# A change to a kernel

A Trainium2 kernel in raw Bass. Each change is traced through the code before it is run; then its result is given, and at the end why.

## The inputs

From the reference program:

~~~python
kernel_name = 'mk_conv_preact_d2_conv_nchw512_r4_cc65c7'
~~~

The reference program's inputs, by name, type and shape:

~~~text
x: float32 [32, 128, 16, 16]
L0_conv_grid1: float32 [128, 12]
L0_conv_base_w1: float32 [16, 128]
L0_conv_spline_w1: float32 [16, 128, 8]
L0_conv_scaler1: float32 [16, 128]
L0_conv_grid2: float32 [16, 12]
L0_conv_base_w2: float32 [128, 16]
L0_conv_spline_w2: float32 [128, 16, 8]
L0_conv_scaler2: float32 [128, 16]
L1_conv_w_pw1: float32 [256, 128]
L1_conv_w_pw2: float32 [128, 256]
L1_conv_star_scale: float32 [1]
L1_conv_star_bias: float32 [1]
L1_conv_rw_fc1_w: float32 [64, 128, 1, 1]
L1_conv_rw_fc1_b: float32 [64]
L1_conv_rw_conv_w: float32 [64, 64, 1, 1]
L1_conv_rw_conv_b: float32 [64]
L1_conv_rw_fc2_w: float32 [1024, 64, 1, 1]
L1_conv_rw_fc2_b: float32 [1024]
L1_conv_sp_fc1_w: float32 [64, 128, 3, 3]
L1_conv_sp_fc1_b: float32 [64]
L1_conv_sp_fc2_w: float32 [1024, 64, 3, 3]
L1_conv_sp_fc2_b: float32 [1024]
L1_conv_complex_weights: float32 [16, 9, 4, 2]
L1_conv_spatial_weights: float32 [16, 16, 4]
~~~

## The kernel

This version passes the check below. Parts that the changes do not touch are left out, as marked.

~~~python
from contextlib import ExitStack
import numpy as np
import concourse.bass as bass
from concourse import mybir
F32 = mybir.dt.float32
F16 = mybir.dt.float16
BF16 = mybir.dt.bfloat16
I32 = mybir.dt.int32
ALU = mybir.AluOpType
ACT = mybir.ActivationFunctionType
AX = mybir.AxisListType.X
P = 128
NB = 32
C = 128
SIDE = 16
HW = SIDE * SIDE
MED = 2 * C
NF = 4
HID = 64
TAPS = 9
KH = 16
KNOTS = 12
ORDER = 3
NK = KNOTS - 1 - ORDER
GROUP = 4
EPS = 1e-5
FMAX = 3.4028235e38
IT = 4
NIT = NB // IT
PAIRS = 5
GROUPS = 6
LEFT_PART = [0, 0, 0, 1, 1, 2]
RIGHT_PART = [0, 1, 2, 0, 1, 0]
BLOCK = 32
LOOP = 7
X_CHUNKS = 8
HALF = NB // 2
NPAIR = HALF // 2
def pair_tap(p):
    return min(2 * p, TAPS - 2)
def slots():
    inner = range(1, SIDE // 2)
    half = SIDE // 2
    found = [((0, 0), (0, half)), ((half, 0), (half, half))]
    for first in (0, 1):
        for ky in range(first, SIDE, 2):
            found += [((ky, kx), (ky, kx)) for kx in inner]
        for ky in range(first, half, 2):
            if ky:
                found += [((ky, kx), (ky, kx)) for kx in (0, half)]
    assert len(found) == P
    return found
# ... lines 53 to 59 left out
    inverse = np.zeros((2, 64, 2, P))
    sym = np.zeros((SIDE, fs, 2, 2, P))
    for n, (fa, fb) in enumerate(slots()):
        odd, col = divmod(n, 64)
# ... lines 64 to 81 left out
    def __init__(self, eng, sem):
        self.eng, self.sem, self.base, self.n = eng, sem, 0, 0
    def did(self, ins):
        ins.then_inc(self.sem, 1)
        self.n += 1
    def settle(self):
        self.eng.wait_ge(self.sem, self.base + self.n)
    def then(self, ins):
        self.did(ins)
        self.settle()
    def enter(self, start, i, per):
        self.base, self.n = start + i * per, 0
    def leave(self, start, rounds, per):
        assert self.n == per, self.n
        self.base, self.n = start + rounds * per, 0
EARLY = {"ident": P, "group": P, "apart": P, "grid1": KNOTS, "spline1": NK * KH, "base1": KH, "scaler1": KH}
KAN2 = {"grid2": KNOTS, "spline2": NK * C, "base2": C, "scaler2": C}
LATER = {"conv": TAPS * HID, "rw1": HID, "pw1": MED, "rwc": P, "pw2": MED, "logit_bias": 32, "hidden_bias": 3,
         "star": 2, "forward": 4 * 64, "inverse": 2 * P, "pixel_filters": 2 * NF}
SYM = {"sym": 4 * 2 * P, "filters": 2 * 2 * NF}
def columns(pack, name):
    lo = sum(list(pack.values())[:list(pack).index(name)])
    return slice(lo, lo + pack[name])
def build(nc, x, early, kan2, later, sym, branch_r, branch_s, out):
    ctx = ExitStack()
    with ctx:
        def sb(name, shape, dt=F32):
            return ctx.enter_context(nc.sbuf_tensor(name, shape, dt))
        def ps(name, shape, dt=F32):
            return ctx.enter_context(nc.psum_tensor(name, shape, dt))
        def sem(name):
            return ctx.enter_context(nc.semaphore(name))
        x_all = sb("x_all", [P, NB, HW])
# ... lines 115 to 119 left out
        def of(tensor, pack, name):
            return tensor[:, columns(pack, name)]
# ... lines 122 to 127 left out
        pw2_t = of(later_sb, LATER, "pw2").rearrange("m (t d) -> m t d", t=2)
# ... lines 129 to 131 left out
        inverse = of(later_sb, LATER, "inverse").rearrange("p (a s) -> p a s", a=2)
# ... lines 133 to 149 left out
        coef = sb("coef", [P, 4, NB])
# ... lines 151 to 171 left out
        z32 = sb("z32", [P, IT, HW])
# ... lines 173 to 185 left out
        f_res = sb("f_res", [P, 4, NF])
        f_part = sb("f_part", [P, 3, 4, NF], BF16)
        by_image = sb("by_image", [P, 2, MED])
        logit = sb("logit", [P, 32, NPAIR])[:, :, :]
        rt_res = sb("rt_res", [P, 32, NPAIR])[:, :, :]
        rt_cols = sb("rt_cols", [P, 2, 2, P, NPAIR], BF16)
        relu_v, sq_v = (sb(name, [P, 512])[:, :] for name in ("relu_v", "sq_v"))
        route = sb("route", [P, 2, P], BF16)
        eo, swt, qt = (sb(name, [P, 2, 256])[:, :, :] for name in ("eo", "swt", "qt"))
        xp = [sb(f"xp{n}", [P, 2, 256])[:, :, :] for n in range(2)]
        spec, t_re, t_im = (sb(name, [P, 2, 2, P]) for name in ("spec", "t_re", "t_im"))
        prod = sb("prod", [P, 2, 2, 2, 64])
        y_sb = sb("y_sb", [P, 2, C])
        folded = sb("folded", [P, 2, P])
        waves = sb("waves", [P, 2, P])
        bank = [ps(f"bank{n}", [P, 512])[:, :] for n in range(8)]
        mixed_slot = bank[4].rearrange("p (m a s) -> p m a s", m=2, a=2)
        mixed_pixel = bank[3].rearrange("p (m s) -> p m s", m=2)
        in_x = [sem(f"in_x{n}") for n in range(X_CHUNKS)]
        in_early, in_kan2, in_later, in_sym, in_branch = (sem(n) for n in (
            "in_early", "in_kan2", "in_later", "in_sym", "in_branch"))
        zeroed, const_set, kan_w_ready, inv_ready = (sem(n) for n in ("zeroed", "const_set", "kan_w_ready", "inv_ready"))
        rt_zeroed = sem("rt_zeroed")
        dve_step, pool_step = sem("dve_step"), sem("pool_step")
        max_cols, max_rows, max_diag, max_done, max_ready = (sem(n) for n in (
            "max_cols", "max_rows", "max_diag", "max_done", "max_ready"))
        scaled, split_hi, split_lo = sem("scaled"), sem("split_hi"), sem("split_lo")
        filt_done, filt_copied, filt_cols, filt_ready = (sem(n) for n in ("filt_done", "filt_copied", "filt_cols", "filt_ready"))
        stats_in, dist_ready, rel_ready, gm_in, gm_out, var_ready, std_ready, kan_in, kan_sig, kan_rhs, kan_done, coef_ready = (
            [sem(f"{name}{half}") for half in range(2)] for name in (
                "stats_in", "dist_ready", "rel_ready", "gm_in", "gm_out", "var_ready", "std_ready", "kan_in", "kan_sig",
                "kan_rhs", "kan_done", "coef_ready"))
        tables_set = sem("tables_set")
        logits_read, win_done = sem("logits_read"), sem("win_done")
        zh_ready, zl_ready = [sem(f"zh_ready{n}") for n in range(NIT)], sem("zl_ready")
        rw1_done, conv_done, rwc_done = sem("rw1_done"), sem("conv_done"), sem("rwc_done")
        r1_ready, s1_ready, r2_ready = sem("r1_ready"), sem("s1_ready"), sem("r2_ready")
        sums_ready, logits_done, copied, turned, soft_in, soft_exp = (sem(n) for n in (
            "sums_ready", "logits_done", "copied", "turned", "soft_in", "soft_exp"))
        rt_ready, rt_dup, rt_done, rt_out = sem("rt_ready"), sem("rt_dup"), sem("rt_done"), sem("rt_out")
        v_done, relu_ready, sq_ready, xp_ready, eo_ready = (sem(n) for n in (
            "v_done", "relu_ready", "sq_ready", "xp_ready", "eo_ready"))
        dft_done, xt_done, w_done, spec_ready, sw_ready = (sem(n) for n in (
            "dft_done", "xt_done", "w_done", "spec_ready", "sw_ready"))
        terms_ready, prod_ready, qt_ready, y_done, y_ready = (sem(n) for n in (
            "terms_ready", "prod_ready", "qt_ready", "y_done", "y_ready"))
        sp_done, sp_added, folded_done, folded_ready, waves_ready, fin_ready, stored = (sem(n) for n in (
            "sp_done", "sp_added", "folded_done", "folded_ready", "waves_ready", "fin_ready", "stored"))
        def one(ap, n):
            if isinstance(n, int):
                return ap[:, n]
            return ap[:, bass.ds(n, 1)].squeeze(1)
        def half_of(half):
            return slice(half * HALF, (half + 1) * HALF)
        def pixels(t):
            return t.rearrange("p k (h w) -> p k h w", w=SIDE)
        def of_part(half, part, last):
            rows = rt_cols[:, half].rearrange("p m (q g f) b -> p (m q) g (f b)", q=4, f=NF)
            first = LEFT_PART.index(part)
            return rows[:, :, first, :] if last is None else rows[:, :, first + 1:last + 1, :]
        kan_bank = [bank[6], bank[7]]
        gm_var, gm_dev, gm_mean, kan_hid, kan_out = ([b[:, n * HALF:(n + 1) * HALF] for b in kan_bank] for n in (0, 1, 2, 4, 6))
        block = ctx.enter_context(nc.Block())
        @block.sync
        def _(sp):
            k = NB // X_CHUNKS
            def load(n):
                sp.dma_start(x_all[:, n * k:(n + 1) * k, :],
                             x[n * k:(n + 1) * k].rearrange("b c h w -> c b (h w)")).then_inc(in_x[n], 16)
            sp.dma_start(early_sb[:, :], early).then_inc(in_early, 16)
            for n in range(X_CHUNKS // 2):
                load(n)
            sp.dma_start(later_sb[:, :], later).then_inc(in_later, 16)
            sp.dma_start(sym_all[:, :], sym).then_inc(in_sym, 16)
            for n in range(X_CHUNKS // 2, X_CHUNKS):
                load(n)
            sp.dma_start(rwf_t[:, :, :], branch_r.rearrange("i (f m) -> i f m", f=NF)).then_inc(in_branch, 16)
            sp.dma_start(sp_t[:, :, :, :], branch_s.rearrange("i (q f m) -> i q f m", q=PAIRS, f=NF)).then_inc(in_branch, 16)
            out_v = out.rearrange("b c h w -> c b (h w)")
            with sp.Fori(0, NB) as i:
                sp.wait_ge(fin_ready, i + 1)
                sp.dma_start(one(out_v, i), one(x_all, i)).then_inc(stored, 16)
            sp.wait_ge(stored, 16 * NB)
        @block.gpsimd
        def _(pool):
            steps = Steps(pool, pool_step)
            pool.memset(f_cols[:, :, :].rearrange("p a b -> p (a b)").bitcast(F32), 0.0).then_inc(zeroed, 1)
            pool.memset(win_p[:, :, :], 0.0).then_inc(zeroed, 1)
            pool.memset(r2_p[:, :], 0.0).then_inc(zeroed, 1)
            pool.memset(t_im[:, :, :, :], 0.0).then_inc(zeroed, 1)
            pool.wait_ge(in_kan2, 16)
            pool.wait_ge(inv_ready, 2)
            pool.tensor_tensor(kan2_t[:, 0:NK, :], kan2_t[:, 0:NK, :],
                               scaler2_sb.unsqueeze(1).broadcast_to([KH, NK, C]), ALU.mult).then_inc(kan_w_ready, 1)
            unused = rt_cols[:, :, :, :, :].rearrange("p h m (q g f) b -> p (h m q) (g f b)", q=4, f=NF)[:, :, GROUPS * NF * NPAIR:]
            pool.memset(unused, 0.0).then_inc(rt_zeroed, 1)
            def places(half, layer):
                n = (C, KH)[layer]
                images = half_of(half)
                pool.wait_ge(inv_ready, 2)
                pool.wait_ge(dist_ready[half], layer + 1)
                for k in range(1, ORDER + 1):
                    m = KNOTS - k
                    pool.tensor_tensor(k_rel[0:n, k - 1, 0:m, images], k_dist[0:n, 0:m, images],
                                       k_inv[0:n, layer, k - 1, 0:m].unsqueeze(2).broadcast_to([n, m, HALF]), ALU.mult).then_inc(rel_ready[half], 1)
            places(0, 0)
            places(0, 1)
            pool.wait_ge(kan_rhs[0], 3)
            pool.wait_ge(split_hi, 1)
            pool.tensor_tensor(split_l[:, :], split_src, split_h[:, :], ALU.subtract).then_inc(split_lo, 1)
            pool.wait_ge(coef_ready[0], 1)
            pool.wait_ge(filt_copied, 1)
# ... lines 298 to 304 left out
            for g in range(GROUPS):
                for branch in range(2):
                    sides = slice(2 * branch, 2 * branch + 2)
                    cells = f_cols[:, sides, :].rearrange("p n (j s g f) -> p n j s g f", j=2, s=2, f=NF)
                    pool.tensor_copy(cells[:, :, :, 1 - branch, g, :],
                                     f_part[:, RIGHT_PART[g], sides, :].unsqueeze(2).broadcast_to([P, 2, 2, NF])).then_inc(filt_cols, 1)
            places(1, 0)
            places(1, 1)
            def products(i):
                pool.wait_ge(terms_ready, 3 * i + 3)
                if not isinstance(i, int) or i >= 1:
                    pool.wait_ge(y_done, i)
                halved = [t[:, :, :, :].rearrange("p m a (o s) -> p m a o s", o=2) for t in (t_re, t_im)]
                pool.tensor_tensor(prod[:, :, :, 0, :], halved[0][:, :, 0], halved[1][:, :, 1], ALU.subtract).then_inc(prod_ready, 1)
                pool.tensor_tensor(prod[:, :, :, 1, :], halved[0][:, :, 1], halved[1][:, :, 0], ALU.add).then_inc(prod_ready, 1)
            def unfold(i, ahead=True):
                pool.wait_ge(folded_ready, 2 * i + 2)
                if ahead:
                    pool.wait_ge(eo_ready, 2 * i + 8)
                if not isinstance(i, int) or i >= 1:
                    pool.wait_ge(fin_ready, i)
                pool.tensor_tensor(waves[:, 0, :], folded[:, 0, :], folded[:, 1, :], ALU.add).then_inc(waves_ready, 1)
                pool.tensor_tensor(waves[:, 1, :], folded[:, 0, :], folded[:, 1, :], ALU.subtract).then_inc(waves_ready, 1)
                pool.wait_ge(waves_ready, 2 * i + 2)
                pool.wait_ge(sp_added, i + 1)
                pool.tensor_tensor(one(x_all, i), one(x_all, i), waves[:, :, :].rearrange("p u s -> p (u s)"), ALU.add).then_inc(fin_ready, 1)
            products(0)
            products(1)
            unfold(0)
            with pool.Fori(1, NB // 2 - 1) as j:
                for i in (2 * j, 2 * j + 1):
                    products(i)
                    unfold(i - 1)
            for i in (NB - 2, NB - 1):
                products(i)
                unfold(i - 1, False)
        @block.scalar
        def _(act):
            act.dma_start(kan2_sb[:, :], kan2).then_inc(in_kan2, 16)
            tables = Steps(act, tables_set)
            def ahead(function):
                tables.settle()
                tables.did(act.activation(scratch[:, :], eps[:, 0:1], function))
            act.wait_ge(const_set, 1)
            ahead(ACT.Sqrt)
            def deviation(half, n):
                act.wait_ge(const_set, 1)
                act.wait_ge(var_ready[half], n)
                act.activation(small[:, 0, half_of(half)], gm_var[half], ACT.Sqrt, bias=eps[:, 0:1]).then_inc(std_ready[half], 1)
            def sigmoid_sum(half, layer):
                n, sums = ((KH, kan_hid), (C, kan_out))[layer]
                act.wait_ge(kan_done[half], layer + 1)
                act.activation(k_in[0:n, 1, half_of(half)], sums[half][0:n, :], ACT.Sigmoid).then_inc(kan_sig[half], 1)
            def sigmoid_in(half, layer):
                n = (C, KH)[layer]
                act.wait_ge(kan_in[half], layer + 1)
                act.activation(k_in[0:n, 1, half_of(half)], k_in[0:n, 0, half_of(half)], ACT.Sigmoid).then_inc(kan_sig[half], 1)
            deviation(0, 1)
            sigmoid_in(0, 0)
            act.wait_ge(filt_done, 1)
            act.activation(f_res[:, 0:2, :], bank[5][:, 0:2 * NF].rearrange("p (a f) -> p a f", a=2), ACT.Identity).then_inc(filt_copied, 1)
            sigmoid_sum(0, 0)
            sigmoid_in(0, 1)
            act.wait_ge(max_ready, 1)
            for n, span in enumerate(spans):
                act.activation(later_sb[:, span], later_sb[:, span], ACT.Identity, scale=w_inv[:, n:n + 1]).then_inc(scaled, 1)
            act.wait_ge(scaled, 3)
            act.activation(split_h[:, :], split_src, ACT.Identity).then_inc(split_hi, 1)
            sigmoid_sum(0, 1)
            ahead(ACT.Sqrt)
            deviation(0, 2)
            def z_high(it, images=range(IT)):
                for k in images:
                    b = it * IT + k
                    act.activation(z_all[:, b, 0, :], x_all[:, b, :], ACT.Identity,
                                   bias=coef[:, 3, b:b + 1], scale=coef[:, 2, b:b + 1]).then_inc(zh_ready[it], 1)
            def route_hidden(it):
                act.wait_ge(rw1_done, it + 1)
                if it >= 1:
                    act.wait_ge(rwc_done, it)
                act.activation(r1[:, :], bank[2 + it % 2], ACT.Relu, bias=bias_col[:, 1:2], scale=w_max[:, 1:2]).then_inc(r1_ready, 1)
            def conv_hidden(it):
                act.wait_ge(conv_done, it + 1)
                for j in range(2):
                    act.activation(s_all[:, it, j].rearrange("p h w -> p (h w)"), bank[it % 2][:, j * HW:(j + 1) * HW], ACT.Relu,
                                   bias=bias_col[:, 0:1], scale=w_max[:, 0:1], accum_out=win[:, 1, 1, it, j:j + 1]).then_inc(s1_ready, 1)
            def second_hidden(it):
                act.wait_ge(rwc_done, it + 1)
                if it >= 1:
                    act.wait_ge(r2_ready, 2 * it)
                for j in range(2):
                    act.activation(r2[:, j, :], bank[5 + it % 2][:, j * HW:(j + 1) * HW], ACT.Relu,
                                   bias=bias_col[:, 2:3], accum_out=r2_sum[:, it, j:j + 1]).then_inc(r2_ready, 1)
            act.wait_ge(coef_ready[0], 1)
            z_high(0, (0, 1))
# ... lines 400 to 405 left out
            act.wait_ge(filt_done, 2)
            act.activation(filters[:, :], bank[4].bitcast(BF16)[:, 0:512], ACT.Identity).then_inc(filt_ready, 1)
            second_hidden(0)
            sigmoid_in(1, 0)
# ... lines 410 to 430 left out
            def logits_copy(half):
                act.wait_ge(logits_done, half + 1)
                if half:
                    act.wait_ge(turned, 1)
                act.activation(by_image[:, :, :].rearrange("p s m -> p (s m)"), bank[7 - 7 * half], ACT.Identity).then_inc(copied, 1)
            def exponentials(half):
                act.wait_ge(soft_in, half + 1)
                act.activation(logit, logit, ACT.Exp).then_inc(soft_exp, 1)
            def repeated_part(half, part):
                act.wait_ge(rt_ready, 3 * half + part + 1)
                copies = of_part(half, part, (2, 4)[part])
                act.activation(copies, of_part(half, part, None).unsqueeze(2).broadcast_to(list(copies.shape)), ACT.Identity).then_inc(rt_dup, 1)
            def relu_square(i):
                act.wait_ge(v_done, i + 1)
                if not isinstance(i, int) or i >= 1:
                    act.wait_ge(sq_ready, i)
                act.activation(relu_v[:, :], bank[0], ACT.Relu, scale=w_max[:, 2:3]).then_inc(relu_ready, 1)
                act.wait_ge(relu_ready, i + 1)
                if not isinstance(i, int) or i >= 1:
                    act.wait_ge(xp_ready, i)
                act.activation(sq_v[:, :], relu_v[:, :], ACT.Square).then_inc(sq_ready, 1)
            def spectrum(i):
                act.wait_ge(dft_done, i + 1)
                if not isinstance(i, int) or i >= 1:
                    act.wait_ge(terms_ready, 3 * i)
                act.activation(spec[:, :, :, :].rearrange("p m a s -> p (m a s)"), bank[2], ACT.Identity).then_inc(spec_ready, 1)
            def spatial_mix(i):
                act.wait_ge(w_done, i + 1)
                if not isinstance(i, int) or i >= 1:
                    act.wait_ge(qt_ready, i)
                act.activation(swt[:, :, :], mixed_pixel, ACT.Identity).then_inc(sw_ready, 1)
            def route_copy(n):
                act.wait_ge(rt_done, n + 1)
                if not isinstance(n, int) or n >= 1:
                    act.wait_ge(w_done, 2 * n)
                act.activation(route[:, :, :], bank[7][:, 0:2 * P].rearrange("p (m c) -> p m c", m=2), ACT.Identity).then_inc(rt_out, 1)
            def y_copy(i):
                act.wait_ge(y_done, i + 1)
                if not isinstance(i, int) or i >= 1:
                    act.wait_ge(folded_done, i)
                act.activation(y_sb[:, :, :].rearrange("p a d -> p (a d)"), bank[1][:, 0:2 * C], ACT.Identity).then_inc(y_ready, 1)
            def folded_copy(i):
                act.wait_ge(folded_done, i + 1)
                if not isinstance(i, int) or i >= 1:
                    act.wait_ge(waves_ready, 2 * i)
                act.activation(folded[:, 0, :], bank[7][:, 2 * P:3 * P], ACT.Identity,
                               bias=one(coef[:, 1, :].unsqueeze(2), i)).then_inc(folded_ready, 1)
                act.activation(folded[:, 1, :], bank[7][:, 3 * P:], ACT.Identity).then_inc(folded_ready, 1)
            logits_copy(0)
            z_high(6)
# ... lines 481 to 497 left out
            second_hidden(7)
            def round_of(i, pair, j, between=None):
                relu_square(i + 2)
                spectrum(i + 1)
                spatial_mix(i + 1)
                if j == 0:
                    route_copy(pair + 1)
                if between:
                    between()
                y_copy(i)
                folded_copy(i)
# ... lines 509 to 515 left out
            round_of(6, 3, 0)
            round_of(7, 3, 1)
            round_of(8, 4, 0)
            repeated_part(1, 0)
            round_of(9, 4, 1)
            repeated_part(1, 1)
            round_of(10, 5, 0)
            round_of(11, 5, 1)
            round_of(12, 6, 0)
            round_of(13, 6, 1)
            with act.Fori(LOOP, NB // 2 - 1) as pair:
                round_of(2 * pair, pair, 0)
                round_of(2 * pair + 1, pair, 1)
            spectrum(NB - 1)
            spatial_mix(NB - 1)
            y_copy(NB - 2)
            folded_copy(NB - 2)
            y_copy(NB - 1)
            folded_copy(NB - 1)
        @block.vector
        def _(dve):
            steps = Steps(dve, dve_step)
            tt = dve.tensor_tensor
            dve.memset(eps[:, :], EPS).then_inc(const_set, 1)
            dve.memset(ones[:, :], 1.0).then_inc(const_set, 1)
            steps.did(dve.memset(k_in[:, 0, :], 0.0))
            dve.wait_ge(in_early, 16)
            tt(kan1_t[:, 0:NK, :], kan1_t[:, 0:NK, :],
               scaler1_sb.unsqueeze(1).broadcast_to([C, NK, KH]), ALU.mult).then_inc(kan_w_ready, 1)
            dve.tensor_copy(ident_b[:, :], ident).then_inc(const_set, 1)
            def inverses(layer, n, grid):
                for k in range(1, ORDER + 1):
                    steps.did(tt(k_den[0:n, layer, k - 1, 0:KNOTS - k], grid[:, k:KNOTS], grid[:, 0:KNOTS - k], ALU.subtract))
                steps.settle()
                for k in range(1, ORDER + 1):
                    last = dve.reciprocal(k_inv[0:n, layer, k - 1, 0:KNOTS - k], k_den[0:n, layer, k - 1, 0:KNOTS - k])
                    if k < ORDER:
                        steps.did(last)
                last.then_inc(inv_ready, 1)
# ... lines 555 to 557 left out
            def statistics(start, stop):
                k = NB // X_CHUNKS
                for b in range(start, stop):
                    if b % k == 0:
                        dve.wait_ge(in_x[b // k], 16)
                    dve.bn_stats(stats[:, b, :], x_all[:, b, :]).then_inc(stats_in[b // HALF], 1)
            t0, t1, t2, t3, t4, t5, _, t6 = (small[:, n, :] for n in range(1, 9))
            def channel_stats(half):
                images = half_of(half)
                m_e, m_o, v_e, v_o = (stats[:, images, n] for n in (1, 4, 2, 5))
                dve.wait_ge(stats_in[half], HALF)
                tt(t0[:, images], m_e, m_o, ALU.add).then_inc(gm_in[half], 1)
                steps.did(tt(t1[:, images], m_e, m_o, ALU.subtract))
                steps.did(tt(t2[:, images], v_e, v_o, ALU.add))
# ... lines 572 to 578 left out
            def group_spread(half, n):
                images = half_of(half)
                dve.wait_ge(gm_out[half], n)
                steps.did(dve.tensor_scalar(t6[:, images], gm_dev[half], (0.5, 1.0)[n - 1], None, ALU.mult))
                if n == 1:
                    steps.did(dve.tensor_scalar(g_mean[:, images], gm_mean[half], 0.5, None, ALU.mult))
                else:
                    steps.did(tt(g_mean[:, images], coef[:, 1, images], gm_mean[half], ALU.subtract))
                steps.settle()
                steps.then(tt(t4[:, images], t6[:, images], t6[:, images], ALU.mult))
                tt(t5[:, images], t4[:, images], var[:, images], ALU.add).then_inc(gm_in[half], 1)
            def inverse_deviation(half, n):
                images = half_of(half)
                dve.wait_ge(std_ready[half], n)
                steps.then(dve.reciprocal(small[:, 7, images], small[:, 0, images]))
            def kan_input(half):
                images = half_of(half)
                inverse_deviation(half, 1)
                steps.then(tt(t1[:, images], t6[:, images], small[:, 7, images], ALU.mult))
                steps.did(tt(nan_mask[:, images], t1[:, images], t1[:, images], ALU.is_equal))
                steps.then(dve.tensor_scalar(t2[:, images], t1[:, images], FMAX, -FMAX, ALU.min, ALU.max))
                dve.copy_predicated(k_in[:, 0, images], nan_mask[:, images], t2[:, images]).then_inc(kan_in[half], 1)
                dve.wait_ge(kan_in[half], 1)
            def kan_layer(half, layer):
# ... lines 603 to 605 left out
                full = [n, KNOTS, HALF]
                tt(k_dist[0:n, :, images], s.broadcast_to(full), grid.unsqueeze(2).broadcast_to(full), ALU.subtract).then_inc(dist_ready[half], 1)
                dve.wait_ge(dist_ready[half], layer + 1)
                steps.then(dve.tensor_scalar(k_ge[0:n, :, images], k_dist[0:n, :, images], 0.0, None, ALU.is_ge))
# ... lines 610 to 623 left out
            def kan_hidden(half):
                images = half_of(half)
                dve.wait_ge(kan_sig[half], 2)
                tt(k_in[0:KH, 0, images], kan_hid[half][0:KH, :], k_in[0:KH, 1, images], ALU.mult).then_inc(kan_in[half], 1)
                dve.wait_ge(kan_in[half], 2)
            def image_coefficients(half):
                ca, cb = (coef[:, n, half_of(half)] for n in range(2))
                images = half_of(half)
                dve.wait_ge(kan_sig[half], 4)
                steps.then(tt(t1[:, images], k_in[:, 1, images], small[:, 7, images], ALU.mult))
                steps.did(tt(t2[:, images], t6[:, images], t1[:, images], ALU.mult))
                steps.then(dve.tensor_scalar(ca, t1[:, images], 1.0, None, ALU.add))
                tt(mean[:, images], t2[:, images], mean[:, images], ALU.add).then_inc(gm_in[half], 1)
                steps.did(dve.scalar_tensor_tensor(out=cb, in0=g_mean[:, images], scalar=-1.0, in1=t1[:, images], op0=ALU.mult, op1=ALU.mult))
                steps.then(tt(t3[:, images], ca, ca, ALU.mult))
                steps.did(tt(var[:, images], t3[:, images], var[:, images], ALU.mult))
                steps.settle()
            def z_coefficients(half):
                images = half_of(half)
                ca, cb, cza, czb = (coef[:, n, images] for n in range(4))
                inverse_deviation(half, 2)
                steps.did(tt(cza, ca, small[:, 7, images], ALU.mult))
                tt(czb, g_mean[:, images], small[:, 7, images], ALU.mult).then_inc(coef_ready[half], 1)
                dve.wait_ge(coef_ready[half], 1)
                steps.settle()
# ... lines 649 to 670 left out
            def z_high(it, images):
                for k in images:
                    b = it * IT + k
                    dve.tensor_scalar(z_all[:, b, 0, :], x_all[:, b, :], coef[:, 2, b:b + 1], coef[:, 3, b:b + 1],
                                      ALU.mult, ALU.add).then_inc(zh_ready[it], 1)
            def z_low(it):
                for k in range(IT):
                    b = it * IT + k
                    steps.did(dve.tensor_scalar(z32[:, k, :], x_all[:, b, :], coef[:, 2, b:b + 1], coef[:, 3, b:b + 1], ALU.mult, ALU.add))
                steps.settle()
                dve.wait_ge(zh_ready[it], IT)
                images = slice(it * IT, (it + 1) * IT)
                tt(z_all[:, images, 1, :], z32[:, :, :], z_all[:, images, 0, :], ALU.subtract).then_inc(zl_ready, 1)
            def edges(lo, hi):
                dve.wait_ge(s1_ready, 2 * hi)
                flat = s_all[:, lo:hi].rearrange("p n j h w -> p (n j) h w")
                r, c = (t[:, lo:hi].rearrange("p n j e -> p (n j) e") for t in (rows, cols_sum))
                steps.did(dve.tensor_reduce(r, flat[:, :, 0:SIDE:SIDE - 1, :], AX, ALU.add))
                steps.did(dve.tensor_reduce(c, flat[:, :, :, 0:SIDE:SIDE - 1].rearrange("p n h e -> p n e h"), AX, ALU.add))
                steps.did(dve.tensor_copy(corners[:, lo:hi].rearrange("p n j a e -> p (n j) a e"),
                                          flat[:, :, 0:SIDE:SIDE - 1, 0:SIDE:SIDE - 1]))
# ... lines 692 to 750 left out
            def logits(half):
                dve.wait_ge(turned, half + 1)
                tt(logit, bank[7 - 7 * half][:, 0:16 * HALF].rearrange("p (t b) -> p t b", b=NPAIR),
                   bias_t.unsqueeze(2).broadcast_to([P, 32, NPAIR]), ALU.add).then_inc(logits_read, 1)
            def centred(half):
                dve.wait_ge(logits_read, half + 1)
                steps.then(dve.tensor_reduce(sm, by_filter.rearrange("p q f b -> p q b f"), AX, ALU.max))
                tt(by_filter, by_filter, sm.unsqueeze(2).broadcast_to(over), ALU.subtract).then_inc(soft_in, 1)
            def routing(half):
                dve.wait_ge(soft_exp, half + 1)
                steps.then(dve.tensor_reduce(sm, by_filter.rearrange("p q f b -> p q b f"), AX, ALU.add))
                steps.then(dve.reciprocal(rt_max[:, 1], sm))
                steps.then(tt(by_filter, by_filter, rt_max[:, 1].unsqueeze(2).broadcast_to(over), ALU.mult))
            def routing_part(half, part):
                own = of_part(half, part, None)
                left = rt_res.rearrange("p (q f) b -> p q (f b)", f=NF)
                src = left if part else logit.rearrange("p (q f) b -> p q (f b)", f=NF)
                if part == 0:
                    dve.wait_ge(rt_zeroed, 1)
                dve.tensor_copy(own, src).then_inc(rt_ready, 1)
                if part < 2:
                    dve.wait_ge(rt_ready, 3 * half + part + 1)
                    steps.then(tt(left, src, own, ALU.subtract))
            def halves(i, p):
                dve.wait_ge(sq_ready, i + 1)
                if not isinstance(i, int) or i >= 2:
                    dve.wait_ge(xt_done, i - 1)
                dve.tensor_scalar(xp[p].rearrange("p t m -> p (t m)"), sq_v, star[:, 0:1],
                                  star[:, 1:2], ALU.mult, ALU.add).then_inc(xp_ready, 1)
                dve.wait_ge(xp_ready, i + 1)
                if not isinstance(i, int) or i >= 1:
                    dve.wait_ge(dft_done, i)
                    dve.wait_ge(eo_ready, 2 * i)
                tt(eo[:, 0, :], xp[p][:, 0, :], xp[p][:, 1, :], ALU.add).then_inc(eo_ready, 1)
                tt(eo[:, 1, :], xp[p][:, 0, :], xp[p][:, 1, :], ALU.subtract).then_inc(eo_ready, 1)
            def terms(i):
                dve.wait_ge(spec_ready, i + 1)
                dve.wait_ge(w_done, i + 1)
                if not isinstance(i, int) or i >= 1:
                    dve.wait_ge(prod_ready, 2 * i)
                wide_shape = [P, 2, 2, P - 2]
                tt(t_re[:, :, :, 2:P], spec[:, :, :, 2:P], mixed_slot[:, :, 0, 2:P].unsqueeze(2).broadcast_to(wide_shape), ALU.mult).then_inc(terms_ready, 1)
                tt(t_im[:, :, :, 2:P], spec[:, :, :, 2:P], mixed_slot[:, :, 1, 2:P].unsqueeze(2).broadcast_to(wide_shape), ALU.mult).then_inc(terms_ready, 1)
                tt(t_re[:, :, :, 0:2], spec[:, :, :, 0:2], mixed_slot[:, :, :, 0:2], ALU.mult).then_inc(terms_ready, 1)
            def spatial(i):
                dve.wait_ge(sw_ready, i + 1)
                dve.wait_ge(xt_done, i + 1)
                if not isinstance(i, int) or i >= 1:
                    dve.wait_ge(sp_done, i)
                tt(qt[:, :, :], bank[5].rearrange("p (m s) -> p m s", m=2), swt[:, :, :], ALU.mult).then_inc(qt_ready, 1)
            def finish(i):
                dve.wait_ge(sp_done, i + 1)
                dve.scalar_tensor_tensor(out=one(x_all, i), in0=one(x_all, i), scalar=one(coef[:, 0, :].unsqueeze(2), i),
                                         in1=bank[6][:, 0:HW], op0=ALU.mult, op1=ALU.add).then_inc(sp_added, 1)
            image_sums(0)
            z_low(5)
# ... lines 807 to 819 left out
            def round_of(i, p):
                halves(i + 2, p)
                terms(i + 1)
                spatial(i + 1)
                finish(i)
# ... lines 825 to 837 left out
            round_of(6, 0)
            routing(1)
            round_of(7, 1)
            routing_part(1, 0)
            round_of(8, 0)
            routing_part(1, 1)
            round_of(9, 1)
            routing_part(1, 2)
            round_of(10, 0)
            round_of(11, 1)
            round_of(12, 0)
            round_of(13, 1)
            with dve.Fori(LOOP, NB // 2 - 1) as j:
                round_of(2 * j, 0)
                round_of(2 * j + 1, 1)
            terms(NB - 1)
            spatial(NB - 1)
            finish(NB - 2)
            finish(NB - 1)
            dve.wait_ge(folded_ready, 2 * NB)
            dve.wait_ge(fin_ready, NB - 1)
            steps.did(tt(waves[:, 0, :], folded[:, 0, :], folded[:, 1, :], ALU.add))
            steps.then(tt(waves[:, 1, :], folded[:, 0, :], folded[:, 1, :], ALU.subtract))
            dve.wait_ge(sp_added, NB)
            tt(x_all[:, NB - 1, :], x_all[:, NB - 1, :], waves[:, :, :].rearrange("p u s -> p (u s)"), ALU.add).then_inc(fin_ready, 1)
        @block.tensor
        def _(pe):
            mm = pe.matmul
            def turn(dst, src, n):
                return pe.transpose(dst, src, ident[0:n, 0:n])
            def group_means(half, n):
                pe.wait_ge(gm_in[half], 2 * n - 1)
                src = (small[:, 1, half_of(half)], mean[:, half_of(half)])[n - 1]
                for dst, w in ((gm_dev[half], apart), (gm_mean[half], group)):
                    last = mm(dst, w, src, start=True, stop=True)
                last.then_inc(gm_out[half], 1)
            def group_variances(half, n):
                pe.wait_ge(gm_in[half], 2 * n)
                mm(gm_var[half], group, small[:, 6, half_of(half)], start=True, stop=True).then_inc(var_ready[half], 1)
            def kan_sums(half, layer):
                n, w, dst, outputs = ((C, kan1_t, kan_hid[half], KH), (KH, kan2_t, kan_out[half], C))[layer]
                pe.wait_ge(kan_w_ready, 2)
                for k in range(NK + 1):
                    if k in (0, NK):
                        pe.wait_ge(kan_rhs[half], 2 * layer + 1 + k // NK)
                    for o in range(0, outputs, 32):
                        outs = slice(o, min(o + 32, outputs))
                        last = mm(dst[outs, :], w[:, k, outs], k_rhs[0:n, k, half_of(half)], start=(k == 0), stop=(k == NK))
                last.then_inc(kan_done[half], 1)
            def stir(n):
                for _ in range(n):
                    mm(bank[1][:, 0:P], group, ident, start=True, stop=True)
# ... lines 890 to 908 left out
            pe.wait_ge(const_set, 3)
            mm(bank[0][:, 256:259], ones[:, :], maxima_d[:, :], start=True, stop=True).then_inc(max_done, 1)
            stir(16)
            kan_sums(0, 1)
# ... lines 913 to 946 left out
            def second_pointwise(it):
                pe.wait_ge(r1_ready, it + 1)
                mm(bank[5 + it % 2], rwc_t, r1[:, :], start=True, stop=True).then_inc(rwc_done, 1)
# ... lines 950 to 984 left out
            def logits(half):
                pe.wait_ge(in_branch, 32)
                pe.wait_ge(sums_ready, 8 * (half + 1))
                for p in range(PAIRS):
                    for f in range(NF):
                        mm(bank[7 - 7 * half][NB * f:NB * f + NB, 0:MED], win_p[:, p, :], sp_t[:, p, f, :],
                           start=(p == 0), stop=(p == PAIRS - 1))
                for f in range(NF):
                    last = mm(bank[7 - 7 * half][NB * f:NB * f + NB, MED:2 * MED], r2_p[:, :], rwf_t[:, f, :], start=True, stop=True)
                last.then_inc(logits_done, 1)
            def turn_logits(half):
                pe.wait_ge(copied, half + 1)
                dst = bank[7 - 7 * half][:, 0:16 * HALF].rearrange("p (m j s f n) -> p s m j f n", j=2, s=2, f=NF, m=2)
                pick = ident.rearrange("p (f n j) -> p j f n", f=NF, j=2)[:, :, :, half * NPAIR:(half + 1) * NPAIR]
                for s in range(2):
                    for m in range(2):
                        last = mm(dst[:, s, m], by_image[:, s, m * P:(m + 1) * P], pick, start=True, stop=True)
                last.then_inc(turned, 1)
            logits(0)
            taps(5, 0)
            def expand(i):
                if not isinstance(i, int) or i >= 1:
                    pe.wait_ge(relu_ready, i)
                z = one(z_all, i)
                for t in range(2):
                    cols = slice(t * P, (t + 1) * P)
                    for n, (part, w) in enumerate(((0, pw1_h), (1, pw1_h), (0, pw1_l))):
                        last = mm(bank[0][:, t * MED:(t + 1) * MED], z[:, part, cols], w, start=(n == 0), stop=(n == 2))
                last.then_inc(v_done, 1)
# ... lines 1014 to 1031 left out
            def mix(i, pair, j):
                pe.wait_ge(rt_out, pair + 1)
                if not isinstance(i, int) or i >= 1:
                    pe.wait_ge(terms_ready, 3 * i)
                    pe.wait_ge(sw_ready, i)
                for m in range(2):
                    for s in range(2):
                        start = BLOCK * (2 * j + s)
                        last = mm(bank[3 + s][:, m * HW:(m + 1) * HW], route[start:start + BLOCK, m, :],
                                  filters[start:start + BLOCK, (1 - s) * HW:(2 - s) * HW], start=True, stop=True)
                last.then_inc(w_done, 1)
            def turn_route(n, half):
                if isinstance(n, int) and n == 0:
                    pe.wait_ge(rt_ready, 3)
                    pe.wait_ge(rt_dup, 2)
                if not isinstance(n, int) or n >= 1:
                    pe.wait_ge(rt_out, n)
                if not isinstance(n, int) or n >= 2:
                    pe.wait_ge(folded_ready, 4 * (n - 1))
                for m in range(2):
                    last = mm(bank[7][:, m * P:(m + 1) * P], one(rt_cols[:, half, m].rearrange("p r b -> p b r"), n - half * NPAIR),
                              ident_b[:, :], start=True, stop=True)
                last.then_inc(rt_done, 1)
            def reduce(i):
                pe.wait_ge(prod_ready, 2 * i + 2)
                if not isinstance(i, int) or i >= 1:
                    pe.wait_ge(y_ready, i)
                for odd in range(2):
                    for m in range(2):
                        last = mm(bank[1][:, odd * C:(odd + 1) * C], prod[:, m, odd].rearrange("p a s -> p (a s)"), pw2_t[:, m, :],
                                  start=(m == 0), stop=(m == 1))
                last.then_inc(y_done, 1)
            def compose(i, turned_routes):
                pe.wait_ge(qt_ready, i + 1)
                if not isinstance(i, int) or i >= 1:
                    pe.wait_ge(sp_added, i)
                for m in range(2):
                    last = mm(bank[6][:, 0:HW], pw2_t[:, m, :], qt[:, m, :], start=(m == 0), stop=(m == 1))
                last.then_inc(sp_done, 1)
                pe.wait_ge(y_ready, i + 1)
                pe.wait_ge(rt_out, turned_routes)
                if not isinstance(i, int) or i >= 1:
                    pe.wait_ge(folded_ready, 2 * i)
                for odd in range(2):
                    last = mm(bank[7][:, (2 + odd) * P:(3 + odd) * P], y_sb[:, odd, :], inverse[:, odd, :], start=True, stop=True)
                last.then_inc(folded_done, 1)
# ... lines 1078 to 1098 left out
            mix(0, 0, 0)
            def round_of(i, pair, j, half=0, between=None):
                if isinstance(i, int) and i == 0:
                    transform(1, 1)
                    expand(2)
                else:
                    if isinstance(i, int) and i == 4:
                        pe.wait_ge(copied, 2)
                    if isinstance(i, int) and i == 5:
                        pe.wait_ge(logits_read, 2)
                    expand(i + 2)
                    transform(i + 1, 1 - j)
                mix(i + 1, pair + j, 1 - j)
                if j == 0:
                    turn_route(pair + 1, half)
                if between:
                    between()
                if isinstance(i, int) and i == 0:
                    pe.wait_ge(s1_ready, 2 * NIT)
                reduce(i)
                if isinstance(i, int) and i == 0:
                    pe.wait_ge(r2_ready, 2 * NIT)
                compose(i, pair + 2)
            def logits_between():
                pe.wait_ge(relu_ready, 6)
                logits(1)
            def turn_between():
                pe.wait_ge(relu_ready, 7)
                turn_logits(1)
            for i in range(HALF - 2):
                round_of(i, i // 2, i % 2, 0, {3: logits_between, 4: turn_between}.get(i))
            pe.wait_ge(rt_ready, 6)
            pe.wait_ge(rt_dup, 4)
            with pe.Fori(0, 4) as k:
                for n in range(4):
                    round_of(4 * k + HALF - 2 + n, 2 * k + NPAIR - 1 + n // 2, n % 2, 1)
            transform(NB - 1, 1)
            mix(NB - 1, NPAIR * 2 - 1, 1)
            reduce(NB - 2)
            compose(NB - 2, NB // 2)
            reduce(NB - 1)
            compose(NB - 1, NB // 2)
def packed(pack, rows, parts):
    assert list(parts) == list(pack)
    flat = [np.reshape(parts[name], (rows, pack[name])) for name in pack]
    return np.ascontiguousarray(np.concatenate(flat, axis=1))
def layout(inputs):
    given = {name.split("_conv_", 1)[-1]: np.asarray(a) for name, a in inputs.items()}
    con = {name: a.astype(np.float32) for name, a in constants().items()}
    twice = lambda a: np.concatenate([a, a])
    rwc = np.zeros((P, P), np.float32)
    rwc[:HID, :HID] = rwc[HID:, HID:] = given["rw_conv_w"][:, :, 0, 0].T
    early = packed(EARLY, P, {
        "ident": con["ident"], "group": con["group"], "apart": con["apart"], "grid1": given["grid1"],
        "spline1": given["spline_w1"].transpose(1, 2, 0), "base1": given["base_w1"].T, "scaler1": given["scaler1"].T,
    })
    kan2 = packed(KAN2, KH, {
# ... lines 1156 to 1175 left out
def kernel(**inputs):
    import concourse.bacc as bacc
    from concourse.bass_utils import run_bass_kernel_spmd
    nc = bacc.Bacc("TRN2", target_bir_lowering=False, num_devices=1)
    arrays, args = {}, []
    for name, a in layout(inputs).items():
        arrays[f"in_{name}"] = a = np.ascontiguousarray(a)
        args.append(nc.dram_tensor(f"in_{name}", a.shape, mybir.dt.from_np(a.dtype), kind="ExternalInput").ap())
    args.append(nc.dram_tensor("out_0", (NB, C, SIDE, SIDE), F32, kind="ExternalOutput").ap())
    build(nc, *args)
    r = run_bass_kernel_spmd(nc, [arrays], core_ids=[0])
    return r.results[0]["out_0"]
~~~

## The check

Each version is built for the chip and then run in the instruction-level simulator with its race detector on. The run must end, and the outputs must be finite and agree with the reference within bounds. A version can fail by a data race, a semaphore race, a deadlock, NaN or inf, wrong values, a read of memory that it has not written, or a refusal by the build. The simulator fills memory that was never written with NaN and refuses most reads of bytes that still belong to an earlier tile. The race detector takes semaphore waits and drains, with what follows from them, as order. Queue order serves between TensorE's matmuls and transposes, except in the row-tile case below; on another engine it does not order a compute instruction's write after an earlier compute instruction's read, whatever the distance. It also counts as data races, when nothing orders them, two engines on one PSUM bank and 32-partition quadrant, reads included; two matmuls from different row tiles of one tiling mode into one bank and quadrant; and two Pool instructions in which different Q7 cores both read or both write the same 16 partitions, the cores being counted from each operand's start partition. A wait on an engine's compute instruction covers its earlier compute instructions. Most reads of SBUF or PSUM bytes last written under another tensor's name are refused, padding included.

## Change 1, to the kernel above

~~~diff
--- before.py
+++ after.py
@@ -198,6 +198,8 @@
         y_sb = sb("y_sb", [P, 2, C])
         folded = sb("folded", [P, 2, P])
         waves = sb("waves", [P, 2, P])
+        inverse_all = sb("inverse_all", [P, 2, HW])
+        t_last = z32[:, :, :].rearrange("p k s -> p (k s)").rearrange("p (c m a s) -> p c m a s", c=2, m=2, a=2)
         bank = [ps(f"bank{n}", [P, 512])[:, :] for n in range(8)]
         mixed_slot = bank[4].rearrange("p (m a s) -> p m a s", m=2, a=2)
         mixed_pixel = bank[3].rearrange("p (m s) -> p m s", m=2)
@@ -229,6 +231,7 @@
             "dft_done", "xt_done", "w_done", "spec_ready", "sw_ready"))
         terms_ready, prod_ready, qt_ready, y_done, y_ready = (sem(n) for n in (
             "terms_ready", "prod_ready", "qt_ready", "y_done", "y_ready"))
+        inverse_ready, x_scaled, last_ready = sem("inverse_ready"), sem("x_scaled"), sem("last_ready")
         sp_done, sp_added, folded_done, folded_ready, waves_ready, fin_ready, stored = (sem(n) for n in (
             "sp_done", "sp_added", "folded_done", "folded_ready", "waves_ready", "fin_ready", "stored"))
         def one(ap, n):
@@ -262,9 +265,11 @@
             sp.dma_start(rwf_t[:, :, :], branch_r.rearrange("i (f m) -> i f m", f=NF)).then_inc(in_branch, 16)
             sp.dma_start(sp_t[:, :, :, :], branch_s.rearrange("i (q f m) -> i q f m", q=PAIRS, f=NF)).then_inc(in_branch, 16)
             out_v = out.rearrange("b c h w -> c b (h w)")
-            with sp.Fori(0, NB) as i:
+            with sp.Fori(0, NB - 1) as i:
                 sp.wait_ge(fin_ready, i + 1)
                 sp.dma_start(one(out_v, i), one(x_all, i)).then_inc(stored, 16)
+            sp.wait_ge(last_ready, 1)
+            sp.dma_start(out_v[:, NB - 1], x_all[:, NB - 1]).then_inc(stored, 16)
             sp.wait_ge(stored, 16 * NB)
         @block.gpsimd
         def _(pool):
@@ -317,7 +322,14 @@
                 halved = [t[:, :, :, :].rearrange("p m a (o s) -> p m a o s", o=2) for t in (t_re, t_im)]
                 pool.tensor_tensor(prod[:, :, :, 0, :], halved[0][:, :, 0], halved[1][:, :, 1], ALU.subtract).then_inc(prod_ready, 1)
                 pool.tensor_tensor(prod[:, :, :, 1, :], halved[0][:, :, 1], halved[1][:, :, 0], ALU.add).then_inc(prod_ready, 1)
-            def unfold(i, ahead=True):
+            def product_last():
+                i = NB - 1
+                pool.wait_ge(terms_ready, 3 * i + 3)
+                pool.wait_ge(y_done, i)
+                pool.wait_ge(prod_ready, 2 * i)
+                halved = [t_last[:, n].rearrange("p m a (o s) -> p m a o s", o=2) for n in range(2)]
+                pool.tensor_tensor(prod[:, :, :, 1, :], halved[0][:, :, 1], halved[1][:, :, 0], ALU.add).then_inc(prod_ready, 1)
+            def unfold(i, ahead=True, between=None):
                 pool.wait_ge(folded_ready, 2 * i + 2)
                 if ahead:
                     pool.wait_ge(eo_ready, 2 * i + 8)
@@ -325,6 +337,8 @@
                     pool.wait_ge(fin_ready, i)
                 pool.tensor_tensor(waves[:, 0, :], folded[:, 0, :], folded[:, 1, :], ALU.add).then_inc(waves_ready, 1)
                 pool.tensor_tensor(waves[:, 1, :], folded[:, 0, :], folded[:, 1, :], ALU.subtract).then_inc(waves_ready, 1)
+                if between:
+                    between()
                 pool.wait_ge(waves_ready, 2 * i + 2)
                 pool.wait_ge(sp_added, i + 1)
                 pool.tensor_tensor(one(x_all, i), one(x_all, i), waves[:, :, :].rearrange("p u s -> p (u s)"), ALU.add).then_inc(fin_ready, 1)
@@ -335,9 +349,9 @@
                 for i in (2 * j, 2 * j + 1):
                     products(i)
                     unfold(i - 1)
-            for i in (NB - 2, NB - 1):
-                products(i)
-                unfold(i - 1, False)
+            products(NB - 2)
+            unfold(NB - 3, False, product_last)
+            unfold(NB - 2, False)
         @block.scalar
         def _(act):
             act.dma_start(kan2_sb[:, :], kan2).then_inc(in_kan2, 16)
@@ -528,10 +542,14 @@
                 round_of(2 * pair + 1, pair, 1)
             spectrum(NB - 1)
             spatial_mix(NB - 1)
+            act.activation(inverse_all[:, :, 0:P], inverse[:, :, :], ACT.Identity).then_inc(inverse_ready, 1)
+            act.activation(inverse_all[:, 0, P:], inverse[:, 0, :], ACT.Identity).then_inc(inverse_ready, 1)
+            act.activation(inverse_all[:, 1, P:], inverse[:, 1, :], ACT.Identity, scale=-1.0).then_inc(inverse_ready, 1)
             y_copy(NB - 2)
             folded_copy(NB - 2)
+            act.activation(x_all[:, NB - 1, :], x_all[:, NB - 1, :], ACT.Identity,
+                           bias=coef[:, 1, NB - 1:NB], scale=coef[:, 0, NB - 1:NB]).then_inc(x_scaled, 1)
             y_copy(NB - 1)
-            folded_copy(NB - 1)
         @block.vector
         def _(dve):
             steps = Steps(dve, dve_step)
@@ -850,16 +868,27 @@
             with dve.Fori(LOOP, NB // 2 - 1) as j:
                 round_of(2 * j, 0)
                 round_of(2 * j + 1, 1)
-            terms(NB - 1)
+            def terms_last():
+                i = NB - 1
+                dve.wait_ge(spec_ready, i + 1)
+                dve.wait_ge(w_done, i + 1)
+                re_last, im_last = t_last[:, 0], t_last[:, 1]
+                wide_shape = [P, 2, 2, P - 2]
+                tt(re_last[:, :, :, 2:P], spec[:, :, :, 2:P], mixed_slot[:, :, 0, 2:P].unsqueeze(2).broadcast_to(wide_shape), ALU.mult).then_inc(terms_ready, 1)
+                tt(im_last[:, :, :, 2:P], spec[:, :, :, 2:P], mixed_slot[:, :, 1, 2:P].unsqueeze(2).broadcast_to(wide_shape), ALU.mult).then_inc(terms_ready, 1)
+                tt(re_last[:, :, :, 0:2], spec[:, :, :, 0:2], mixed_slot[:, :, :, 0:2], ALU.mult).then_inc(terms_ready, 1)
+            steps.did(dve.memset(t_last[:, 1, :, :, 0:2], 0.0))
+            terms_last()
+            steps.settle()
+            dve.wait_ge(terms_ready, 3 * NB)
+            dve.wait_ge(y_done, NB - 1)
+            halved = [t_last[:, n].rearrange("p m a (o s) -> p m a o s", o=2) for n in range(2)]
+            tt(prod[:, :, :, 0, :], halved[0][:, :, 0], halved[1][:, :, 1], ALU.subtract).then_inc(prod_ready, 1)
             spatial(NB - 1)
             finish(NB - 2)
-            finish(NB - 1)
-            dve.wait_ge(folded_ready, 2 * NB)
-            dve.wait_ge(fin_ready, NB - 1)
-            steps.did(tt(waves[:, 0, :], folded[:, 0, :], folded[:, 1, :], ALU.add))
-            steps.then(tt(waves[:, 1, :], folded[:, 0, :], folded[:, 1, :], ALU.subtract))
-            dve.wait_ge(sp_added, NB)
-            tt(x_all[:, NB - 1, :], x_all[:, NB - 1, :], waves[:, :, :].rearrange("p u s -> p (u s)"), ALU.add).then_inc(fin_ready, 1)
+            dve.wait_ge(sp_done, NB)
+            dve.wait_ge(x_scaled, 1)
+            tt(x_all[:, NB - 1, :], x_all[:, NB - 1, :], bank[6][:, 0:HW], ALU.add).then_inc(last_ready, 1)
         @block.tensor
         def _(pe):
             mm = pe.matmul
@@ -1137,7 +1166,15 @@
             reduce(NB - 2)
             compose(NB - 2, NB // 2)
             reduce(NB - 1)
-            compose(NB - 1, NB // 2)
+            pe.wait_ge(qt_ready, NB)
+            pe.wait_ge(sp_added, NB - 1)
+            for m in range(2):
+                mm(bank[6][:, 0:HW], pw2_t[:, m, :], qt[:, m, :], start=(m == 0), stop=False)
+            pe.wait_ge(y_ready, NB)
+            pe.wait_ge(inverse_ready, 3)
+            for odd in range(2):
+                last = mm(bank[6][:, 0:HW], y_sb[:, odd, :], inverse_all[:, odd, :], start=False, stop=(odd == 1))
+            last.then_inc(sp_done, 1)
 def packed(pack, rows, parts):
     assert list(parts) == list(pack)
     flat = [np.reshape(parts[name], (rows, pack[name])) for name in pack]
~~~

### Trace

1. The diff, in order.
 - New SBUF `inverse_all` [P, 2, 256] fp32, and a view `t_last` of `z32`.
 - Three new semaphores: `inverse_ready`, `x_scaled`, `last_ready`.
 - Sync: the output loop shrinks to 31 trips. The last image waits `last_ready`.
 - Pool: `product_last` writes the second half of `prod` inside `unfold(29)`. The old `products(31)` goes.
 - ACT: three copies fill `inverse_all`, `x_all[:, 31]` is scaled in place, and `folded_copy(31)` goes.
 - DVE: `terms_last` goes into `t_last`, and DVE writes the other half of `prod`. The last finish becomes one add from bank 6.
 - PE: the last compose becomes four matmuls accumulating in bank 6.

2. The view. `z32` is [P, 4, 256], 1024 columns. `(c m a s)` with c=m=a=2 gives s=128, so `t_last[:, n]` is [P, 2, 2, 128], the shape of `t_re` and `t_im`. Terms write re 2:128, im 2:128 and re 0:2. Im columns 0:2 come from `dve.memset(t_last[:, 1, :, :, 0:2], 0.0)`, which matches Pool's zeroing of `t_im`. Every byte read is written, under the name `z32`.

3. Could the memset overtake an older reader of `z32`? The printed reader is `z_low`, on DVE, which increments `zl_ready`. After it DVE settles further steps, for example `steps.then` in `routing(1)`, and a wait on an engine's compute instruction covers its earlier compute instructions. That orders the reads before the memset.

4. Does DVE read its terms too early? It runs `steps.settle()` for the memset and `dve.wait_ge(terms_ready, 96)` for all three terms; 31 earlier images gave 93. Pool waits 3*31+3 = 96 too, and that wait covers the memset, earlier on DVE. The Trainium skill's Vector page warns that the DRAIN does not protect a same-engine read after write; here explicit waits do.

5. Was dropping the `prod_ready` wait from `terms_last` safe? `terms(31)` waited 62 because it overwrote `t_re`/`t_im` while Pool could still be reading them. `t_last` is separate storage, so `products(30)` is undisturbed. `spec` and bank 4 are guarded by `spec_ready` 32 and `w_done` 32.

6. `prod` now has two writers. DVE writes index 0 of the fourth dimension, Pool index 1, so they are disjoint. PE's `reduce(30)` must finish first: both wait `y_done` 31, its increment. Pool also waits `prod_ready` 62, its own `products(30)`. For DVE, `y_done` 31 follows PE's wait for `prod_ready` 62, so Pool's old writes are ordered as well.

7. Can `prod_ready` be met by the wrong increment? Pool supplies 62 through image 30. Neither new increment can fire before `y_done` 31, which follows PE's wait for 62. So 62 always means the first 31 products. The two late increments are unordered with each other, but the only remaining wait is PE's 64, which needs both. No wait asks for 63.

8. Can `product_last` inside `unfold(29)` stall the ring? `unfold(29)` has already issued its two `waves_ready` increments, reaching 60, and that is what ACT's `folded_copy(30)` needs. Pool waits for terms 96. DVE needs `spec_ready` 32 and `w_done` 32.
 - ACT reaches `spectrum(31)` after `folded_copy(29)`, which needs `waves_ready` 58 from `unfold(28)`.
 - PE's `mix(31)` needs `terms_ready` 93 and `sw_ready` 31, both from earlier rounds.
 - `reduce(30)` needs `prod_ready` 62 and `y_ready` 30, both earlier.
 None needs `fin_ready` 30. The body of transform is not fully printed, but its call is unchanged.

9. DVE's `y_done` 31 precedes `spatial(31)` and `finish(30)`. Does PE need either before `reduce(30)`? No. `compose(30)` needs `qt_ready` 31 (`spatial(30)`) and `sp_added` 30 (`finish(29)`), both from the last loop trip. Then `sp_done` 31 releases `spatial(31)` and `finish(30)`, giving `qt_ready` 32 and `sp_added` 31 for the last PE block. No cycle.

10. PE's last group. `sp_added` 31 says DVE has read image 30 out of bank 6. The first matmul has `start=True` over columns 0:256, the next three `start=False` on the same columns and quadrants, and no other group enters bank 6 between. By the Trainium skill's PSUM page the first clears the bits and overwrites, and the rest add. `y_ready` 32 gives image 31's `y_sb`; `y_copy(31)` waits `folded_done` 31, so it does not overwrite `y_sb` under `compose(30)`. `inverse_ready` 3 covers all three copies. DVE waits `sp_done` 32 before it reads, so the bank has one user at a time.

11. The arithmetic. The old code built f0+f1 in columns 0:128 and f0−f1 in 128:256, with the bias in f0, hence in both. `inverse_all` is [inv0, inv0] for odd 0 and [inv1, −inv1] for odd 1, so the matmuls yield the same sums. ACT computes x·coef0 + coef1 for image 31, and DVE adds bank 6. The result equals the old finish plus waves, apart from rounding.

12. Sources of ACT's new reads. `inverse` is in `later_sb`, loaded by DMA; its order reaches ACT through the maxima handshake partly left out and also through PE's `folded_done`, which follows PE reads of the same columns. `coef` rows 0 and 1 precede DVE's `z_coefficients`, long consumed. `x_all[:, 31]` was last read for z and statistics. Its z data fed `expand(31)`, whose `v_done` ACT has waited for, and DVE's `z_low` reads lie behind later DVE semaphores that ACT waits on.

13. `x_all[:, 31]` then goes ACT → `x_scaled` → DVE → `last_ready` → DMA. The DVE add has one SBUF and one PSUM input, a legal pair. No other engine touches that image.

14. Remaining counts. `fin_ready` reaches 31 from `unfold(0..30)`, and the sync loop ends at 31. `unfold(30)` needs `folded_ready` 62, `waves_ready` 62 and `sp_added` 31, all supplied. `stored` gets 31+1 increments of 16, reaching 512. The old `folded_ready` 64 wait went with its producer; the highest wait in `turn_route` is 56. `inverse_all` adds 2 KiB; the full SBUF total cannot be formed.

15. Forecast: no fault found. The riskiest access is the split write of `prod` under a shared `prod_ready`. `dve.wait_ge(y_done, NB - 1)` and its Pool twin close it, with PE waiting for 64. The residual risk is in unprinted lines and SBUF space.

Verdict before the run: it passes the check (chance of passing: 90 in 100).

### Result

The version passed the check. It also gave the right result on a Trainium2 chip.

## Why change 1 passed

A near version failed with a semaphore race:

~~~text
SemaphoreRace: DVE (I-1692) increments semaphore 206:fin_ready from 31 to 32 and is not ordered after SP (I-3553)'s wait for it >= 30, which can be met by Pool (I-245) (incremented it to 30) and also by this update: on hardware the wait may pass after either.
~~~

From that version to this one:

~~~diff
--- before.py
+++ after.py
@@ -232,5 +232,5 @@
         terms_ready, prod_ready, qt_ready, y_done, y_ready = (sem(n) for n in (
             "terms_ready", "prod_ready", "qt_ready", "y_done", "y_ready"))
-        inverse_ready, x_scaled = sem("inverse_ready"), sem("x_scaled")
+        inverse_ready, x_scaled, last_ready = sem("inverse_ready"), sem("x_scaled"), sem("last_ready")
         sp_done, sp_added, folded_done, folded_ready, waves_ready, fin_ready, stored = (sem(n) for n in (
             "sp_done", "sp_added", "folded_done", "folded_ready", "waves_ready", "fin_ready", "stored"))
@@ -266,7 +266,9 @@
             sp.dma_start(sp_t[:, :, :, :], branch_s.rearrange("i (q f m) -> i q f m", q=PAIRS, f=NF)).then_inc(in_branch, 16)
             out_v = out.rearrange("b c h w -> c b (h w)")
-            with sp.Fori(0, NB) as i:
+            with sp.Fori(0, NB - 1) as i:
                 sp.wait_ge(fin_ready, i + 1)
                 sp.dma_start(one(out_v, i), one(x_all, i)).then_inc(stored, 16)
+            sp.wait_ge(last_ready, 1)
+            sp.dma_start(out_v[:, NB - 1], x_all[:, NB - 1]).then_inc(stored, 16)
             sp.wait_ge(stored, 16 * NB)
         @block.gpsimd
@@ -887,5 +889,5 @@
             dve.wait_ge(sp_done, NB)
             dve.wait_ge(x_scaled, 1)
-            tt(x_all[:, NB - 1, :], x_all[:, NB - 1, :], bank[6][:, 0:HW], ALU.add).then_inc(fin_ready, 1)
+            tt(x_all[:, NB - 1, :], x_all[:, NB - 1, :], bank[6][:, 0:HW], ALU.add).then_inc(last_ready, 1)
         @block.tensor
         def _(pe):
~~~

The fragile place is the handover of the last image to the output queue. In the near version DVE's final add incremented `fin_ready`, which Pool also increments. That add waits `sp_done` 32 and `x_scaled` 1. Behind `sp_done` 32 stands `prod_ready` 64, which includes Pool's `product_last`. That call runs inside `unfold(29)` before its add, so it proves only `fin_ready` 29. DVE's increment could therefore turn 29 into 30 and meet SP's wait for 30, releasing the store of image 29 before Pool adds its waves. The message names this pair: DVE's update, and SP's wait for >= 30 that Pool's increment to 30 should meet.

The rule, from the message, is that an increment which a wait did not count, and by which it can also be met, must be ordered after that wait or after the increments it counted. This version gives the add its own semaphore: `then_inc(last_ready, 1)`, one increment and one `sp.wait_ge(last_ready, 1)`. `fin_ready` is then incremented by Pool alone, and `sp.Fori(0, NB - 1)` stops at its count of 31.

The kernel before the change also had DVE increment `fin_ready`. It was protected by `dve.wait_ge(fin_ready, NB - 1)`, which put the count at 31 first. The change removes that wait. The near version on a chip: not run.

The trace in hindsight. The deciding facts are split over steps 13 and 14: `last_ready` carries image 31, and `fin_ready` reaches 31 "from `unfold(0..30)`". Neither asks what the removed `dve.wait_ge(fin_ready, NB - 1)` had protected, so the riskiest access was placed at `prod`.

Step 7 is false in "the only remaining wait is PE's 64": Pool's `pool.wait_ge(prod_ready, 2 * i)`, for 62, may still be pending. It is harmless, because `y_done` 31 already implies 62.

Step 12 rests partly on left-out lines for the load of `inverse`; step 14 could not form the SBUF total. The pass settles the space and, for the simulator, the order. The chip's correct result shows no harm in that run.

To carry over. When a final step moves between engines and its waits are removed, check every semaphore it still increments: if another engine also increments it, confirm that the new increment cannot arrive early and meet a wait meant for the other's.
